# First full kernel: layernorm, per-key-softmax attention and a top-2 mixture of experts in two passes, with hand-placed semaphores

A Trainium2 kernel in raw Bass, reviewed for correctness before it was run.

## The reference

~~~python
import numpy as np
import jax
import jax.numpy as jnp
def _softmax(x, axis=-1):
    return jax.nn.softmax(x, axis=axis)
def _gelu(x):
    return jax.nn.gelu(x, approximate=True)
def _silu(x):
    return jax.nn.silu(x)
def _sigmoid(x):
    return jax.nn.sigmoid(x)
def _layernorm(x, axis=-1, eps=1e-05):
    m = jnp.mean(x, axis=axis, keepdims=True)
    v = jnp.var(x, axis=axis, keepdims=True)
    return (x - m) / jnp.sqrt(v + eps)
def _scatter_add(tgt, idx, src, axis=0):
    return tgt.at[idx].add(src)
def _segment_sum(src, seg, n):
    return jax.ops.segment_sum(src, seg, n)
kernel_name = 'mk_prb_d1_jaxref_r8_77c25b'
def setup_inputs(seed: int=0):
    np.random.seed(seed)
    _w = jnp.asarray
    def _L0_attn_setup():
        import math
        import jax, jax.numpy as jnp
        import numpy as np
        B, L, D, H, DK = (4, 128, 128, 16, 64)
        key = jax.random.key(seed)
        ks = jax.random.split(key, 9)
        s = 0.02
        return {'source': jax.random.normal(ks[0], (B, L, D), dtype=jnp.float32), 'Wq': jax.random.normal(ks[1], (H, D, DK), dtype=jnp.float32) * s, 'bq': jax.random.normal(ks[2], (H, DK), dtype=jnp.float32) * s, 'Wk': jax.random.normal(ks[3], (H, D, DK), dtype=jnp.float32) * s, 'bk': jax.random.normal(ks[4], (H, DK), dtype=jnp.float32) * s, 'Wv': jax.random.normal(ks[5], (H, D, DK), dtype=jnp.float32) * s, 'bv': jax.random.normal(ks[6], (H, DK), dtype=jnp.float32) * s, 'Wc': jax.random.normal(ks[7], (H * DK, D), dtype=jnp.float32) * s, 'bc': jax.random.normal(ks[8], (D,), dtype=jnp.float32) * s}
    _L0_attn_in = _L0_attn_setup()
    def _L0_ffn_setup():
        import jax, jax.numpy as jnp
        import numpy as np
        E = 8
        TOP_K = 2
        ROUTE_SCALE = 1.0
        ALPHA = 1.702
        LIMIT = 7.0
        D = 128
        F = 128
        B, S = (2, 128)
        def swiglu(h):
            g = jnp.minimum(h[..., ::2], LIMIT)
            l = jnp.clip(h[..., 1::2], -LIMIT, LIMIT)
            return g * jax.nn.sigmoid(ALPHA * g) * (l + 1.0)
        if __name__ == '__main__':
            out = reference(**setup_inputs())
            print(out.shape, out.dtype)
        key = jax.random.key(seed)
        ks = jax.random.split(key, 16)
        sd = 1.0 / np.sqrt(D)
        sf = 1.0 / np.sqrt(F)
        return {'x': jax.random.normal(ks[0], (B, S, D), jnp.float32), 'gate_w': jax.random.normal(ks[1], (E, D), jnp.float32) * sd, 'gate_b': jax.random.normal(ks[2], (E,), jnp.float32) * 0.01, 'w1': jax.random.normal(ks[3], (E, 2 * F, D), jnp.float32) * sd, 'b1': jax.random.normal(ks[4], (E, 2 * F), jnp.float32) * 0.01, 'w3': jax.random.normal(ks[5], (E, 2 * F, D), jnp.float32) * sd, 'b3': jax.random.normal(ks[6], (E, 2 * F), jnp.float32) * 0.01, 'w2': jax.random.normal(ks[7], (E, D, F), jnp.float32) * sf, 'b2': jax.random.normal(ks[8], (E, D), jnp.float32) * 0.01, 'sw1': jax.random.normal(ks[9], (2 * F, D), jnp.float32) * sd, 'sb1': jax.random.normal(ks[10], (2 * F,), jnp.float32) * 0.01, 'sw3': jax.random.normal(ks[11], (2 * F, D), jnp.float32) * sd, 'sb3': jax.random.normal(ks[12], (2 * F,), jnp.float32) * 0.01, 'sw2': jax.random.normal(ks[13], (D, F), jnp.float32) * sf, 'sb2': jax.random.normal(ks[14], (D,), jnp.float32) * 0.01}
    _L0_ffn_in = _L0_ffn_setup()
    _d = {'L0_attn_source': _L0_attn_in['source'], 'L0_attn_Wq': _L0_attn_in['Wq'], 'L0_attn_bq': _L0_attn_in['bq'], 'L0_attn_Wk': _L0_attn_in['Wk'], 'L0_attn_bk': _L0_attn_in['bk'], 'L0_attn_Wv': _L0_attn_in['Wv'], 'L0_attn_bv': _L0_attn_in['bv'], 'L0_attn_Wc': _L0_attn_in['Wc'], 'L0_attn_bc': _L0_attn_in['bc'], 'L0_ffn_gate_w': _L0_ffn_in['gate_w'], 'L0_ffn_gate_b': _L0_ffn_in['gate_b'], 'L0_ffn_w1': _L0_ffn_in['w1'], 'L0_ffn_b1': _L0_ffn_in['b1'], 'L0_ffn_w3': _L0_ffn_in['w3'], 'L0_ffn_b3': _L0_ffn_in['b3'], 'L0_ffn_w2': _L0_ffn_in['w2'], 'L0_ffn_b2': _L0_ffn_in['b2'], 'L0_ffn_sw1': _L0_ffn_in['sw1'], 'L0_ffn_sb1': _L0_ffn_in['sb1'], 'L0_ffn_sw3': _L0_ffn_in['sw3'], 'L0_ffn_sb3': _L0_ffn_in['sb3'], 'L0_ffn_sw2': _L0_ffn_in['sw2'], 'L0_ffn_sb2': _L0_ffn_in['sb2']}
    _x0 = _d['L0_attn_source']
    _d['L0_attn_source'] = jax.random.normal(jax.random.fold_in(jax.random.key(seed), 1), (32, 256, 128), dtype=_x0.dtype)
    del _x0
    return _d
def reference(L0_attn_source, L0_attn_Wq, L0_attn_bq, L0_attn_Wk, L0_attn_bk, L0_attn_Wv, L0_attn_bv, L0_attn_Wc, L0_attn_bc, L0_ffn_gate_w, L0_ffn_gate_b, L0_ffn_w1, L0_ffn_b1, L0_ffn_w3, L0_ffn_b3, L0_ffn_w2, L0_ffn_b2, L0_ffn_sw1, L0_ffn_sb1, L0_ffn_sw3, L0_ffn_sb3, L0_ffn_sw2, L0_ffn_sb2):
    def _L0_attn_ref(source, Wq, bq, Wk, bk, Wv, bv, Wc, bc):
        import math
        import jax, jax.numpy as jnp
        import numpy as np
        B, L, D, H, DK = (4, 128, 128, 16, 64)
        Ln = source.shape[1]
        dk = Wq.shape[-1]
        q = jnp.einsum('bld,hdk->bhlk', source, Wq) + bq[None, :, None, :]
        k = jnp.einsum('bld,hdk->bhlk', source, Wk) + bk[None, :, None, :]
        v = jnp.einsum('bld,hdk->bhlk', source, Wv) + bv[None, :, None, :]
        scores = jnp.einsum('bhqd,bhkd->bhqk', q, k) / math.sqrt(dk)
        mask = jnp.triu(jnp.full((Ln, Ln), -jnp.inf, dtype=scores.dtype), k=1)
        attn = jax.nn.softmax(scores + mask, axis=2)
        out = jnp.einsum('bhqk,bhkd->bhqd', attn, v)
        heads = out.transpose(0, 2, 1, 3).reshape(out.shape[0], Ln, -1)
        return heads @ Wc + bc
    def _L0_ffn_ref(x, gate_w, gate_b, w1, b1, w3, b3, w2, b2, sw1, sb1, sw3, sb3, sw2, sb2):
        import jax, jax.numpy as jnp
        import numpy as np
        E = 8
        TOP_K = 2
        ROUTE_SCALE = 1.0
        ALPHA = 1.702
        LIMIT = 7.0
        D = 128
        F = 128
        B, S = (2, 128)
        def swiglu(h):
            g = jnp.minimum(h[..., ::2], LIMIT)
            l = jnp.clip(h[..., 1::2], -LIMIT, LIMIT)
            return g * jax.nn.sigmoid(ALPHA * g) * (l + 1.0)
        if __name__ == '__main__':
            out = reference(**setup_inputs())
            print(out.shape, out.dtype)
        inp_shape = x.shape
        xt = x.reshape(-1, D)
        logits = xt @ gate_w.T
        scores = jax.nn.softmax(logits.astype(jnp.float32), axis=-1)
        biased = scores + gate_b.astype(jnp.float32)
        idx = jax.lax.top_k(biased, TOP_K)[1]
        weights = (jnp.take_along_axis(scores, idx, axis=-1) * ROUTE_SCALE).astype(x.dtype)
        cw = jnp.sum(jax.nn.one_hot(idx, E, dtype=x.dtype) * weights[..., None], axis=1)
        h1 = jnp.einsum('td,efd->etf', xt, w1) + b1[:, None, :]
        h3 = jnp.einsum('td,efd->etf', xt, w3) + b3[:, None, :]
        a = swiglu(h1 * h3)
        y = jnp.einsum('etf,edf->etd', a, w2) + b2[:, None, :]
        routed = jnp.einsum('te,etd->td', cw, y)
        sh = swiglu((xt @ sw1.T + sb1) * (xt @ sw3.T + sb3))
        shared = sh @ sw2.T + sb2
        return (routed + shared).reshape(inp_shape)
    x = L0_attn_source
    xn = _layernorm(x, axis=-1)
    x = x + _L0_attn_ref(xn, L0_attn_Wq, L0_attn_bq, L0_attn_Wk, L0_attn_bk, L0_attn_Wv, L0_attn_bv, L0_attn_Wc, L0_attn_bc) + _L0_ffn_ref(xn, L0_ffn_gate_w, L0_ffn_gate_b, L0_ffn_w1, L0_ffn_b1, L0_ffn_w3, L0_ffn_b3, L0_ffn_w2, L0_ffn_b2, L0_ffn_sw1, L0_ffn_sb1, L0_ffn_sw3, L0_ffn_sb3, L0_ffn_sw2, L0_ffn_sb2)
    return x
_drawn_inputs = setup_inputs
def setup_inputs(seed=0):
    import zlib
    import numpy as np
    out = dict(_drawn_inputs(seed))
    spreads = {}
    factors = {'L0_attn_Wq': 8.0,
     'L0_attn_bq': 64.0,
     'L0_attn_Wk': 8.0,
     'L0_attn_bk': 8.0,
     'L0_attn_Wv': 3.716,
     'L0_attn_bv': 4.507,
     'L0_attn_Wc': 2.904,
     'L0_attn_bc': 3.936,
     'L0_ffn_b1': 8.0,
     'L0_ffn_b3': 8.0,
     'L0_ffn_b2': 23.99,
     'L0_ffn_sb1': 6.761,
     'L0_ffn_sb3': 7.356,
     'L0_ffn_sb2': 8.0}
    for name, (base, spread) in spreads.items():
        noise = np.random.default_rng([zlib.crc32(name.encode()), seed]).standard_normal(out[name].shape)
        drawn = base * np.exp(spread * noise) if base else spread * noise
        out[name] = jnp.asarray(drawn.astype(out[name].dtype))
    for name, factor in factors.items():
        out[name] = (out[name] * factor).astype(out[name].dtype)
    return out
~~~

## The kernel

A first version; none has passed the check yet.

The kernel first brings the weights into transposed, split form. It normalises and transposes all tokens once, saves them to DRAM, and computes the routing for every token. A second pass takes one sequence at a time and interleaves eight head pairs with eighteen expert units, accumulating both branches into one PSUM bank. Float32r matmuls on high and low halves keep near-fp32 accuracy. Five engines run their own loops, with semaphore targets computed from the trip number.

~~~python
from contextlib import ExitStack
import concourse.bass as bass
from concourse import mybir
ALU = mybir.AluOpType
ACT = mybir.ActivationFunctionType
AX = mybir.AxisListType
F32 = mybir.dt.float32
F32R = mybir.dt.float32r
P = 128
H, DK = 16, 64
PAIRS = H // 2
E = 8
LIMIT = 7.0
ALPHA = 1.702
EPS = 1e-5
MASKED = -1e30
GROUP = 4
def causal_cols(kt, L):
    return L - P * kt
def build(nc, source, Wq, bq, Wk, bk, Wv, bv, Wc, bc, gate_w, gate_b, w1, b1, w3, b3, w2, b2,
          sw1, sb1, sw3, sb3, sw2, sb2, out):
    B, L, D = source.shape
    assert D == P and L == 2 * P
    KT = L // P
    TILES = B * KT
    GROUPS = TILES // GROUP
    NE = E + 1
    SCALE = float(DK) ** -0.5
    QCOLS = [causal_cols(kt, L) for kt in range(KT)]
    QOFF = [sum(QCOLS[:kt]) for kt in range(KT)]
    SW = sum(QCOLS)
    SMALL = 17
    ROUTED = 19
    x_rows = source.rearrange("b l d -> (b l) d")
    out_rows = out.rearrange("b l d -> (b l) d")
    xnT_dram = nc.dram_tensor("xnT_dram", (B, P, 2 * L), F32).ap()
    ctx = ExitStack()
    with ctx:
        def sb(name, shape, dt=F32):
            return ctx.enter_context(nc.sbuf_tensor(name, shape, dt))
        def ps(name):
            return ctx.enter_context(nc.psum_tensor(name, [P, 512], F32))
        def sem(name):
            return ctx.enter_context(nc.semaphore(name))
        ident = sb("ident", [P, P])
        mask = sb("mask", [P, L])
        ones2 = sb("ones2", [P, P], F32R)
        wqkv = [sb(f"wqkv{part}", [P, 3, H * DK], F32R) for part in range(2)]
        w13 = [sb(f"w13{part}", [P, NE, 4 * P], F32R) for part in range(2)]
        w2T = sb("w2T", [P, NE, P])
        wc = sb("wc", [P, PAIRS, P])
        gateT = [sb(f"gateT{part}", [P, E], F32R) for part in range(2)]
        b13 = sb("b13", [P, NE, 4 * P], F32R)
        bvr = sb("bvr", [P, H * DK], F32R)
        bqk = sb("bqk", [P, 2, PAIRS])
        gate_bb = sb("gate_bb", [P, E])
        out_bias = sb("out_bias", [P, 3, P])
        b2_bb = sb("b2_bb", [P, E, P])
        bias_raw = sb("bias_raw", [P, NE, 2, 2 * P])
        bv_raw = sb("bv_raw", [P, H * DK])
        raw = sb("raw", [P, 4, 1024])
        xg = sb("xg", [P, 2, GROUP, P])
        stats = sb("stats", [P, 2, GROUP, 6])
        moments = sb("moments", [P, 2, GROUP, 2])
        rstd = sb("rstd", [P, 2, GROUP])
        xnT = [sb(f"xnT{part}", [P, 2, GROUP * P], F32R) for part in range(2)]
        logits = sb("logits", [P, TILES, E])
        gtmp = [sb(f"gtmp{i}", [P, TILES, E]) for i in range(3)]
        gred = sb("gred", [P, TILES])
        gred2 = sb("gred2", [P, TILES])
        rank_key = sb("rank_key", [P, E])
        combine = sb("combine", [P, TILES, NE])
        half_cw = sb("half_cw", [P, 2, KT, NE])
        xT = [sb(f"xT{par}", [P, 2, L], F32R) for par in range(2)]
        xres = [sb(f"xres{par}", [P, KT, P]) for par in range(2)]
        yout = [sb(f"yout{par}", [P, KT, P]) for par in range(2)]
        qk = sb("qk", [P, 2, 2, L])
        masked_s = sb("masked_s", [P, 2, 2, SW])
        probs = sb("probs", [P, 2, 2, SW])
        neg_max = sb("neg_max", [P, 2, 2, KT])
        denom = sb("denom", [P, 2, KT, 2])
        rdenom = sb("rdenom", [P, 2, KT, 2])
        vs = sb("vs", [P, 2, KT, P])
        headsT = sb("headsT", [P, 2, L])
        h1 = sb("h1", [P, 2, 2 * P])
        hgl = sb("hgl", [P, 2, 2 * P])
        gmin = sb("gmin", [P, 2, P])
        lclip = sb("lclip", [P, 2, P])
        lscaled = sb("lscaled", [P, 2, P])
        th = sb("th", [P, 2, P])
        tg = sb("tg", [P, 2, P])
        act_a = sb("act_a", [P, 2, P])
        aT = sb("aT", [P, 2, P])
        p_qk, p_v, p_s0, p_s1, p_o, p_acc, p_h, p_t = [ps(n) for n in
            ("p_qk", "p_v", "p_s0", "p_s1", "p_o", "p_acc", "p_h", "p_t")]
        p_s = [p_s0, p_s1]
        logit_ps = p_v[:, :].rearrange("p (t e) -> p t e", e=E)
        zeroed = sem("zeroed")
        consts = sem("consts")
        raw_qkv_in = sem("raw_qkv_in")
        raw_13_in = [sem(f"raw_13_in{i}") for i in range(2)]
        raw_w2_in = sem("raw_w2_in")
        small_in = sem("small_in")
        wT_done = sem("wT_done")
        wT_evac_hi = sem("wT_evac_hi")
        wT_evac = sem("wT_evac")
        qkv_hi = sem("qkv_hi")
        weights_ready = sem("weights_ready")
        dve_step = sem("dve_step")
        xg_in = [sem(f"xg_in{i}") for i in range(2)]
        stats_done = sem("stats_done")
        moments_done = sem("moments_done")
        var_done = sem("var_done")
        std_done = sem("std_done")
        rstd_done = sem("rstd_done")
        xn_done = sem("xn_done")
        xnT_done = sem("xnT_done")
        xnT_hi = sem("xnT_hi")
        xnT_lo = sem("xnT_lo")
        xnT_stored = [sem(f"xnT_stored{i}") for i in range(2)]
        logits_done = sem("logits_done")
        gate_exp = sem("gate_exp")
        gate_sub = sem("gate_sub")
        routed = sem("routed")
        xT_in = [sem(f"xT_in{i}") for i in range(2)]
        xres_in = [sem(f"xres_in{i}") for i in range(2)]
        resid_done = sem("resid_done")
        out_stored = [sem(f"out_stored{i}") for i in range(2)]
        y_ready = sem("y_ready")
        qk_proj = sem("qk_proj")
        qk_ready = sem("qk_ready")
        scores_done = sem("scores_done")
        masked = sem("masked")
        probs_ready = sem("probs_ready")
        rdenom_done = sem("rdenom_done")
        v_proj = sem("v_proj")
        v_scaled = sem("v_scaled")
        av_done = sem("av_done")
        heads_ready = sem("heads_ready")
        wc_done = sem("wc_done")
        h_done = sem("h_done")
        h1_copied = sem("h1_copied")
        hgl_done = sem("hgl_done")
        g_ready = sem("g_ready")
        l_ready = sem("l_ready")
        l_scaled = sem("l_scaled")
        tanh_done = sem("tanh_done")
        tg_done = sem("tg_done")
        a_ready = sem("a_ready")
        aT_done = sem("aT_done")
        aT_ready = sem("aT_ready")
        y_done = sem("y_done")
        cw_ready = sem("cw_ready")
        b2_step = sem("b2_step")
        waits_apart = sem("waits_apart")
        def apart(eng):
            eng.sem_inc(waits_apart, 1)
        block = ctx.enter_context(nc.Block())
        def w13_raw(e):
            return raw[:, 2 + e % 2, 0:4 * P].rearrange("p (w u d) -> p w u d", w=2, u=2)
        def w2_raw():
            return raw[:, 0:2, :].rearrange("p a b -> p (a b)")[:, 0:NE * P].rearrange("p (e f) -> p e f", e=NE)
        gate_raw = raw[0:E, 1, 896:1024]
        UNITS = [(tt, e) for tt in range(KT) for e in range(NE)]
        STEPS = PAIRS + 2
        NU = len(UNITS)
        def units_of(step):
            return range(min(2 * step, NU), min(2 * step + 2, NU))
        @block.sync
        def _(sp):
            for i, w in enumerate((Wq, Wk, Wv)):
                sp.dma_start(raw[:, i, :].rearrange("p (h k) -> p h k", h=H),
                             w.rearrange("h d k -> d h k")).then_inc(raw_qkv_in, 16)
            small = [
                (wc[:, :, :], Wc.rearrange("(c p) n -> p c n", p=P)),
                (bqk[:, 0, :], bq.rearrange("(c u) k -> (u k) c", u=2)),
                (bqk[:, 1, :], bk.rearrange("(c u) k -> (u k) c", u=2)),
                (gate_bb[:, :], gate_b.rearrange("(a e) -> a e", a=1).to_broadcast([P, E])),
                (out_bias[:, 0, :], bc.rearrange("(a e) -> a e", a=1).to_broadcast([P, P])),
                (out_bias[:, 1, :], sb2.rearrange("(a e) -> a e", a=1).to_broadcast([P, P])),
                (b2_bb[:, :, :].rearrange("p e d -> p (e d)"),
                 b2.rearrange("(a e) d -> a (e d)", a=1).to_broadcast([P, E * P])),
            ]
            for row in (0, 32):
                small += [
                    (bv_raw[row:row + 1, :], bv.rearrange("(a h) k -> a (h k)", a=1)),
                    (bias_raw[row:row + 1, 0:E, 0, :], b1.rearrange("(a e) f -> a e f", a=1)),
                    (bias_raw[row:row + 1, 0:E, 1, :], b3.rearrange("(a e) f -> a e f", a=1)),
                    (bias_raw[row:row + 1, E, 0, :], sb1.rearrange("(a f) -> a f", a=1)),
                    (bias_raw[row:row + 1, E, 1, :], sb3.rearrange("(a f) -> a f", a=1)),
                ]
            bqk_t = bqk[:, 0, :].tensor
            for dst, src in small:
                sp.dma_start(dst, src, allow_slow_non_contiguous=dst.tensor is bqk_t).then_inc(small_in, 16)
            assert len(small) == SMALL
            for e in range(NE):
                if e == 0:
                    sp.wait_ge(weights_ready, 1)
                if e >= 2:
                    sp.wait_ge(wT_done, e - 1)
                for i, w in enumerate((w1[e], w3[e]) if e < E else (sw1, sw3)):
                    sp.dma_start(w13_raw(e)[:, i], w.rearrange("(u p) d -> p u d", p=P)).then_inc(raw_13_in[e % 2], 16)
            sp.wait_ge(weights_ready, 1)
            sp.dma_start(w2_raw()[:, 0:E, :], w2.rearrange("e d f -> d e f")).then_inc(raw_w2_in, 16)
            sp.dma_start(w2_raw()[:, E, :], sw2).then_inc(raw_w2_in, 16)
            sp.dma_start(gate_raw, gate_w).then_inc(raw_w2_in, 16)
            def load_x(g, par):
                sp.dma_start(xg[:, par], x_rows[bass.ds(g * GROUP * P, GROUP * P)]
                             .rearrange("(t p) d -> p t d", p=P)).then_inc(xg_in[par], 16)
            def store_xnT(g, par):
                sp.wait_ge(xnT_lo, g + 1)
                apart(sp)
                for part in range(2):
                    dst = xnT_dram[bass.ds(g * (GROUP // KT), GROUP // KT)].rearrange("s p (a l) -> p s a l", a=2)[:, :, part]
                    sp.dma_start(dst, xnT[part][:, par].bitcast(F32).rearrange("p (s l) -> p s l", l=L)).then_inc(xnT_stored[par], 16)
            load_x(0, 0)
            load_x(1, 1)
            with sp.Fori(0, GROUPS // 2 - 1) as i:
                for par in range(2):
                    sp.wait_ge(xnT_done, 2 * i + par + 1)
                    apart(sp)
                    load_x(2 * i + par + 2, par)
                    store_xnT(2 * i + par, par)
            store_xnT(GROUPS - 2, 0)
            store_xnT(GROUPS - 1, 1)
            for par in range(2):
                sp.wait_ge(xnT_stored[par], 16 * GROUPS)
            def load_seq(i, par):
                b = 2 * i + par
                sp.dma_start(xT[par][:, :, :].bitcast(F32).rearrange("p a l -> p (a l)"), xnT_dram[bass.ds(b, 1)].rearrange("s p n -> (s p) n")).then_inc(xT_in[par], 16)
                sp.dma_start(xres[par][:, :, :], x_rows[bass.ds(b * L, L)].rearrange("(t p) d -> p t d", p=P)).then_inc(xres_in[par], 16)
            def store_seq(i, par):
                b = 2 * i + par
                sp.wait_ge(y_ready, b + 1)
                apart(sp)
                sp.dma_start(out_rows[bass.ds(b * L, L)].rearrange("(t p) d -> p t d", p=P),
                             yout[par][:, :, :]).then_inc(out_stored[par], 16)
            load_seq(0, 0)
            load_seq(0, 1)
            with sp.Fori(1, B // 2) as i:
                for par in range(2):
                    sp.wait_ge(y_ready, 2 * i + par - 1)
                    apart(sp)
                    sp.wait_ge(wc_done, PAIRS * (2 * i + par - 1))
                    apart(sp)
                    load_seq(i, par)
                    store_seq(i - 1, par)
            for par in range(2):
                store_seq(B // 2 - 1, par)
            for par in range(2):
                sp.wait_ge(out_stored[par], 16 * (B // 2))
        @block.gpsimd
        def _(pool):
            pool.memset(ident[:, :], 0.0).then_inc(zeroed, 1)
            pool.memset(mask[:, :], 0.0).then_inc(zeroed, 1)
            pool.memset(ones2[:, :].bitcast(F32), 0.0).then_inc(zeroed, 1)
            pool.memset(b13[:, :, :].bitcast(F32), 0.0).then_inc(zeroed, 1)
            pool.memset(bvr[:, :].bitcast(F32), 0.0).then_inc(zeroed, 1)
            for e in range(E):
                pool.memset(rank_key[:, e:e + 1], float(E - e)).then_inc(zeroed, 1)
            pool.memset(combine[:, :, :].rearrange("p t e -> p (t e)"), 1.0).then_inc(zeroed, 1)
            pool.wait_ge(zeroed, 6 + E)
            pool.affine_select(out=ident[:, :], in_=ident[:, :], compare_op=ALU.not_equal, fill=1.0, base=0,
                               pattern=[[-1, P]], channel_multiplier=1).then_inc(consts, 1)
            pool.affine_select(out=mask[:, 0:P], in_=mask[:, 0:P], compare_op=ALU.is_ge, fill=MASKED, base=0,
                               pattern=[[1, P]], channel_multiplier=-1).then_inc(consts, 1)
            for n, row in enumerate((0, 32)):
                pool.wait_ge(consts, 2 + n)
                pool.memset(ones2[row:row + 1, :].bitcast(F32), 1.0).then_inc(consts, 1)
            def residual(i, par):
                b = 2 * i + par
                pool.wait_ge(xres_in[par], 16 * (i + 1))
                pool.tensor_tensor(xres[par][:, :, :], xres[par][:, :, :],
                                   out_bias[:, 2, :].unsqueeze(1).to_broadcast([P, KT, P]), ALU.add).then_inc(resid_done, 1)
            def weights_of_seq(i, par):
                b = 2 * i + par
                if not (isinstance(i, int) and i == 0):
                    pool.wait_ge(y_ready, b - 1)
                pool.tensor_copy(half_cw[:, par, :, :], combine[:, bass.ds(b * KT, KT), :]).then_inc(cw_ready, 1)
            pool.wait_ge(weights_ready, 2)
            pool.wait_ge(routed, ROUTED)
            for par in range(2):
                weights_of_seq(0, par)
                residual(0, par)
            with pool.Fori(1, B // 2) as i:
                for par in range(2):
                    weights_of_seq(i, par)
                    residual(i, par)
        @block.scalar
        def _(act):
            act.wait_ge(raw_qkv_in, 48)
            for i in range(3):
                act.activation(wqkv[0][:, i, :], raw[:, i, :], ACT.Copy).then_inc(qkv_hi, 1)
            for e in range(NE):
                act.wait_ge(wT_done, e + 1)
                for w in range(2):
                    act.activation(w13[0][:, e, 2 * P * w:2 * P * (w + 1)].rearrange("p (two j) -> p two j", two=2),
                                   p_s[e % 2][:, 2 * P * w:2 * P * (w + 1)].rearrange("p (j two) -> p two j", two=2),
                                   ACT.Copy).then_inc(wT_evac_hi, 1)
            for k, bank in enumerate((p_o, p_h, p_t)):
                n = min(4, NE - 4 * k)
                act.wait_ge(wT_done, NE + k + 1)
                act.activation(w2T[:, 4 * k:4 * k + n, :].rearrange("p e d -> p (e d)"), bank[:, 0:n * P],
                               ACT.Copy, scale=0.5).then_inc(weights_ready, 1)
            act.activation(gateT[0][:, :], p_t[:, P:P + E], ACT.Copy).then_inc(wT_evac_hi, 1)
            def first_pass(g, par, first=False):
                act.wait_ge(var_done, g + 1)
                act.activation(rstd[:, par, :], rstd[:, par, :], ACT.Sqrt).then_inc(std_done, 1)
                act.wait_ge(xnT_done, g + 1)
                if not first:
                    act.wait_ge(xnT_stored[par], 16 * (g - par))
                act.activation(xnT[0][:, par, :], p_s[par][:, :], ACT.Copy).then_inc(xnT_hi, 1)
            for par in range(2):
                first_pass(par, par, first=True)
            with act.Fori(1, GROUPS // 2) as i:
                for par in range(2):
                    first_pass(2 * i + par, par)
            act.wait_ge(gate_sub, 2)
            act.activation(gtmp[0][:, :, :], gtmp[0][:, :, :], ACT.Exp).then_inc(gate_exp, 1)
            def qk_evac(b, p):
                act.wait_ge(qk_proj, PAIRS * b + p + 1)
                for j in range(2):
                    ins = act.activation(qk[:, p % 2, j, :], p_qk[:, j * L:(j + 1) * L], ACT.Identity,
                                         bias=bqk[:, j, p:p + 1])
                ins.then_inc(qk_ready, 1)
            def exps(b, p, first):
                if not (first and p < 2):
                    act.wait_ge(av_done, PAIRS * b + p - 1)
                    act.wait_ge(rdenom_done, PAIRS * b + p - 1)
                for hh in range(2):
                    act.wait_ge(masked, 2 * (PAIRS * b + p) + hh + 1)
                    for kt in range(KT):
                        cols = slice(QOFF[kt], QOFF[kt] + QCOLS[kt])
                        ins = act.activation(probs[:, p % 2, hh, cols], masked_s[:, p % 2, hh, cols], ACT.Exp,
                                             bias=neg_max[:, p % 2, hh, kt:kt + 1], scale=-1.0,
                                             accum_out=denom[:, p % 2, kt, hh:hh + 1])
                ins.then_inc(probs_ready, 1)
            def heads_evac(b, p, first):
                act.wait_ge(av_done, PAIRS * b + p + 1)
                if not (first and p < 2):
                    act.wait_ge(wc_done, PAIRS * b + p - 1)
                act.activation(headsT[:, p % 2, :], p_o[:, 0:L], ACT.Copy).then_inc(heads_ready, 1)
            def copy_h1(b, u, first):
                act.wait_ge(h_done, NU * b + u + 1)
                if not (first and u < 2):
                    act.wait_ge(hgl_done, NU * b + u - 1)
                act.activation(h1[:, u % 2, :], p_h[:, 0:2 * P], ACT.Copy).then_inc(h1_copied, 1)
            def tanh(b, u, first):
                act.wait_ge(g_ready, NU * b + u + 1)
                if not (first and u < 2):
                    act.wait_ge(tg_done, NU * b + u - 1)
                act.activation(th[:, u % 2, :], gmin[:, u % 2, :], ACT.Tanh, scale=ALPHA / 2).then_inc(tanh_done, 1)
            def evac_aT(b, u, first):
                act.wait_ge(aT_done, NU * b + u + 1)
                if not (first and u < 2):
                    act.wait_ge(y_done, NU * b + u - 1)
                act.activation(aT[:, u % 2, :], p_t[:, 0:P], ACT.Copy).then_inc(aT_ready, 1)
            def sequence(i, par, first):
                b = 2 * i + par
                qk_evac(b, 0)
                for s in range(STEPS):
                    if s < PAIRS:
                        exps(b, s, first)
                    for u in units_of(s):
                        copy_h1(b, u, first)
                        tanh(b, u, first)
                        evac_aT(b, u, first)
                    if s + 1 < PAIRS:
                        qk_evac(b, s + 1)
                    if 1 <= s <= PAIRS:
                        heads_evac(b, s - 1, first)
            for par in range(2):
                sequence(0, par, par == 0)
            with act.Fori(1, B // 2) as i:
                for par in range(2):
                    sequence(i, par, False)
        @block.tensor
        def _(pe):
            def three(dst, stat, mov, start, stop, **kw):
                pe.matmul(dst, stat[0], mov[0], start=start, stop=False, **kw)
                pe.matmul(dst, stat[1], mov[0], start=False, stop=False, **kw)
                return pe.matmul(dst, stat[0], mov[1], start=False, stop=stop, **kw)
            pe.wait_ge(consts, 4)
            for e in range(NE):
                pe.wait_ge(raw_13_in[e % 2], 32 * (e // 2 + 1))
                if e >= 2:
                    pe.wait_ge(wT_evac, e - 1)
                for w in range(2):
                    for u in range(2):
                        ins = pe.transpose(p_s[e % 2][:, (2 * w + u) * P:(2 * w + u + 1) * P], w13_raw(e)[:, w, u, :], ident[:, :])
                ins.then_inc(wT_done, 1)
            pe.wait_ge(raw_w2_in, 48)
            for k, bank in enumerate((p_o, p_h, p_t)):
                for e in range(4 * k, min(4 * k + 4, NE)):
                    ins = pe.transpose(bank[:, (e % 4) * P:(e % 4 + 1) * P], w2_raw()[:, e, :], ident[:, :])
                if k == 2:
                    ins = pe.transpose(p_t[:, P:P + E], gate_raw, ident[0:E, 0:E])
                ins.then_inc(wT_done, 1)
            def transposes(g, par, first=False):
                pe.wait_ge(xn_done, g + 1)
                if not first:
                    pe.wait_ge(xnT_lo, g - 1)
                for t in range(GROUP):
                    ins = pe.transpose(p_s[par][:, t * P:(t + 1) * P], xg[:, par, t, :], ident[:, :])
                ins.then_inc(xnT_done, 1)
            def gate(g, par):
                pe.wait_ge(xnT_lo, g + 1)
                for t in range(GROUP):
                    cols = slice(t * P, (t + 1) * P)
                    ins = three(logit_ps[:, bass.ds(g * GROUP + t, 1), :].rearrange("p a e -> p (a e)"),
                                [xnT[k][:, par, cols] for k in range(2)], [gateT[k][:, :] for k in range(2)],
                                start=True, stop=True, skip_group_check=True)
                ins.then_inc(logits_done, 1)
            pe.wait_ge(weights_ready, 6)
            transposes(0, 0, first=True)
            transposes(1, 1, first=True)
            gate(0, 0)
            with pe.Fori(1, GROUPS // 2) as i:
                transposes(2 * i, 0)
                gate(2 * i - 1, 1)
                transposes(2 * i + 1, 1)
                gate(2 * i, 0)
            gate(GROUPS - 1, 1)
            def project_qk(b, i, p, par):
                if p == 0:
                    pe.wait_ge(xT_in[par], 16 * (i + 1))
                if not (isinstance(b, int) and b == 0 and p == 0):
                    pe.wait_ge(qk_ready, PAIRS * b + p)
                for j in range(2):
                    ins = three(p_qk[:, j * L:(j + 1) * L], [w[:, j, p * P:(p + 1) * P] for w in wqkv],
                                [xT[par][:, k, :] for k in range(2)], start=True, stop=True)
                ins.then_inc(qk_proj, 1)
            def scores(b, p, first):
                pe.wait_ge(qk_ready, PAIRS * b + p + 1)
                for hh in range(2):
                    if not (first and p == 0):
                        pe.wait_ge(masked, 2 * (PAIRS * b + p) + hh - 1)
                    rows = slice(DK * hh, DK * (hh + 1))
                    for kt in range(KT):
                        ins = pe.matmul(p_s[hh][:, QOFF[kt]:QOFF[kt] + QCOLS[kt]],
                                        qk[rows, p % 2, 1, kt * P:(kt + 1) * P], qk[rows, p % 2, 0, kt * P:L],
                                        start=True, stop=True, skip_group_check=True)
                    ins.then_inc(scores_done, 1)
            def project_v(b, g, par):
                if not (isinstance(b, int) and b == 0 and g == 0):
                    pe.wait_ge(v_scaled, PAIRS * b + 2 * g)
                else:
                    pe.wait_ge(gate_sub, 1)
                cols = slice(g * 2 * P, (g + 1) * 2 * P)
                for kt in range(KT):
                    dst = p_v[:, kt * 2 * P:(kt + 1) * 2 * P]
                    three(dst, [xT[par][:, k, kt * P:(kt + 1) * P] for k in range(2)],
                          [w[:, 2, cols] for w in wqkv], start=True, stop=False)
                    ins = pe.matmul(dst, ones2[:, :], bvr[:, cols], start=False, stop=True)
                ins.then_inc(v_proj, 1)
            def values(b, p):
                pe.wait_ge(v_scaled, PAIRS * b + p + 1)
                if not (isinstance(b, int) and b == 0 and p == 0):
                    pe.wait_ge(heads_ready, PAIRS * b + p)
                for kt in range(KT):
                    for hh in range(2):
                        rows = slice(DK * hh, DK * (hh + 1))
                        ins = pe.matmul(p_o[rows, kt * P:L], vs[:, p % 2, kt, rows],
                                        probs[:, p % 2, hh, QOFF[kt]:QOFF[kt] + QCOLS[kt]],
                                        start=(kt == 0), stop=(kt == KT - 1), skip_group_check=True)
                ins.then_inc(av_done, 1)
            def out_projection(b, p, last):
                pe.wait_ge(heads_ready, PAIRS * b + p + 1)
                for tt in range(KT):
                    ins = pe.matmul(p_acc[:, tt * P:(tt + 1) * P], headsT[:, p % 2, tt * P:(tt + 1) * P], wc[:, p, :],
                                    start=False, stop=last and tt == KT - 1, skip_group_check=True)
                ins.then_inc(wc_done, 1)
            def expert_in(b, u, par):
                tt, e = UNITS[u]
                if not (isinstance(b, int) and b == 0 and u == 0):
                    pe.wait_ge(hgl_done, NU * b + u)
                three(p_h[:, :], [xT[par][:, k, tt * P:(tt + 1) * P] for k in range(2)],
                      [w[:, e, :] for w in w13], start=True, stop=False)
                pe.matmul(p_h[:, :], ones2[:, :], b13[:, e, :], start=False, stop=True).then_inc(h_done, 1)
            def expert_turn(b, u):
                pe.wait_ge(a_ready, NU * b + u + 1)
                if not (isinstance(b, int) and b == 0 and u == 0):
                    pe.wait_ge(aT_ready, NU * b + u)
                pe.transpose(p_t[:, 0:P], act_a[:, u % 2, :], ident[:, :]).then_inc(aT_done, 1)
            def expert_out(b, u, first):
                tt, e = UNITS[u]
                pe.wait_ge(aT_ready, NU * b + u + 1)
                if u == 0 and not (isinstance(b, int) and b == 0):
                    pe.wait_ge(y_ready, b)
                pe.matmul(p_acc[:, tt * P:(tt + 1) * P], aT[:, u % 2, :], w2T[:, e, :], start=(u == 0), stop=False,
                          skip_group_check=True).then_inc(y_done, 1)
            def sequence(i, par, first):
                b = 2 * i + par
                project_qk(b, i, 0, par)
                for s in range(STEPS):
                    if s < PAIRS:
                        scores(b, s, first)
                        if s % 2 == 0:
                            project_v(b, s // 2, par)
                    for u in units_of(s):
                        expert_in(b, u, par)
                        expert_turn(b, u)
                        expert_out(b, u, first)
                    if s + 1 < PAIRS:
                        project_qk(b, i, s + 1, par)
                    if 1 <= s <= PAIRS:
                        values(b, s - 1)
                    if s >= 2:
                        out_projection(b, s - 2, s == STEPS - 1)
            for par in range(2):
                sequence(0, par, par == 0)
            with pe.Fori(1, B // 2) as i:
                for par in range(2):
                    sequence(i, par, False)
        @block.vector
        def _(dve):
            for i in range(3):
                dve.wait_ge(qkv_hi, i + 1)
                ins = dve.tensor_tensor(wqkv[1][:, i, :], raw[:, i, :], wqkv[0][:, i, :].bitcast(F32), ALU.subtract)
            ins.then_inc(weights_ready, 1)
            dve.wait_ge(small_in, 16 * SMALL)
            dve.wait_ge(zeroed, 6 + E)
            dve.wait_ge(consts, 4)
            n = 0
            for w in range(2):
                src = bias_raw[:, :, w, :].rearrange("p e (j two) -> p e two j", two=2)
                dst = b13[:, :, 2 * P * w:2 * P * (w + 1)].rearrange("p e (two j) -> p e two j", two=2)
                for e in range(NE):
                    for row in (0, 32):
                        dve.tensor_copy(dst[row:row + 1, e], src[row:row + 1, e]).then_inc(dve_step, 1)
                        n += 1
            for row in (0, 32):
                dve.tensor_copy(bvr[row:row + 1, :], bv_raw[row:row + 1, :]).then_inc(dve_step, 1)
                n += 1
            dve.wait_ge(dve_step, n)
            for w in range(2):
                src = bias_raw[32:33, :, w, :].rearrange("p e (j two) -> p e two j", two=2)
                dst = b13[32:33, :, 2 * P * w:2 * P * (w + 1)].rearrange("p e (two j) -> p e two j", two=2)
                for e in range(NE):
                    dve.tensor_tensor(dst[:, e], src[:, e], dst[:, e].bitcast(F32), ALU.subtract)
            dve.tensor_tensor(bvr[32:33, :], bv_raw[32:33, :], bvr[32:33, :].bitcast(F32), ALU.subtract)
            dve.tensor_tensor(out_bias[:, 2, :], out_bias[:, 0, :], out_bias[:, 1, :], ALU.add).then_inc(weights_ready, 1)
            for e in range(NE):
                dve.wait_ge(wT_evac_hi, 2 * e + 2)
                for w in range(2):
                    def halves(t):
                        return t[:, 2 * P * w:2 * P * (w + 1)].rearrange("p (two j) -> p two j", two=2)
                    ins = dve.tensor_tensor(halves(w13[1][:, e]), p_s[e % 2][:, 2 * P * w:2 * P * (w + 1)].rearrange("p (j two) -> p two j", two=2),
                                            halves(w13[0][:, e]).bitcast(F32), ALU.subtract)
                ins.then_inc(wT_evac, 1)
            dve.wait_ge(wT_evac_hi, 2 * NE + 1)
            dve.tensor_tensor(gateT[1][:, :], p_t[:, P:P + E], gateT[0][:, :].bitcast(F32), ALU.subtract).then_inc(weights_ready, 1)
            def first_pass(g, i, par, first=False):
                dve.wait_ge(xg_in[par], 16 * (i + 1))
                for t in range(GROUP):
                    ins = dve.bn_stats(stats[:, par, t, :], xg[:, par, t, :])
                ins.then_inc(stats_done, 1)
                dve.wait_ge(stats_done, g + 1)
                apart(dve)
                for t in range(GROUP):
                    ins = dve.bn_aggr(moments[:, par, t, :], stats[:, par, t, :])
                ins.then_inc(moments_done, 1)
                dve.wait_ge(moments_done, g + 1)
                dve.tensor_scalar(rstd[:, par, :], moments[:, par, :, 1], EPS, None, ALU.add).then_inc(var_done, 1)
                dve.wait_ge(std_done, g + 1)
                dve.reciprocal(rstd[:, par, :], rstd[:, par, :]).then_inc(rstd_done, 1)
                dve.wait_ge(rstd_done, g + 1)
                for t in range(GROUP):
                    ins = dve.tensor_scalar(xg[:, par, t, :], xg[:, par, t, :], moments[:, par, t, 0:1], rstd[:, par, t:t + 1],
                                            ALU.subtract, ALU.mult)
                ins.then_inc(xn_done, 1)
                dve.wait_ge(xnT_hi, g + 1)
                if not first:
                    dve.wait_ge(logits_done, g - 1)
                dve.tensor_tensor(xnT[1][:, par, :], p_s[par][:, :], xnT[0][:, par, :].bitcast(F32), ALU.subtract).then_inc(xnT_lo, 1)
            for par in range(2):
                first_pass(par, 0, par, first=True)
            with dve.Fori(1, GROUPS // 2) as i:
                for par in range(2):
                    first_pass(2 * i + par, i, par)
            k = [0]
            def then(ins):
                k[0] += 1
                ins.then_inc(routed, 1)
                dve.wait_ge(routed, k[0])
            def per_expert(t):
                return t[:, :].unsqueeze(2).to_broadcast([P, TILES, E])
            ex, biased, hit = gtmp
            dve.wait_ge(logits_done, GROUPS)
            dve.tensor_copy(logits[:, :, :], logit_ps).then_inc(gate_sub, 1)
            dve.wait_ge(gate_sub, 1)
            then(dve.tensor_reduce(gred[:, :], logits[:, :, :], AX.X, ALU.max))
            dve.tensor_tensor(ex[:, :, :], logits[:, :, :], per_expert(gred), ALU.subtract).then_inc(gate_sub, 1)
            dve.wait_ge(gate_exp, 1)
            then(dve.tensor_reduce(gred[:, :], ex[:, :, :], AX.X, ALU.add))
            then(dve.reciprocal(gred2[:, :], gred[:, :]))
            then(dve.tensor_tensor(logits[:, :, :], ex[:, :, :], per_expert(gred2), ALU.mult))
            then(dve.tensor_tensor(biased[:, :, :], logits[:, :, :], gate_bb[:, :].unsqueeze(1).to_broadcast([P, TILES, E]), ALU.add))
            keys = rank_key[:, :].unsqueeze(1).to_broadcast([P, TILES, E])
            for choice in range(2):
                then(dve.tensor_reduce(gred[:, :], biased[:, :, :], AX.X, ALU.max))
                then(dve.tensor_tensor(hit[:, :, :], biased[:, :, :], per_expert(gred), ALU.is_equal))
                then(dve.tensor_tensor(hit[:, :, :], hit[:, :, :], keys, ALU.mult))
                then(dve.tensor_reduce(gred[:, :], hit[:, :, :], AX.X, ALU.max))
                then(dve.tensor_tensor(ex[:, :, :] if choice else hit[:, :, :], keys, per_expert(gred), ALU.is_equal))
                if choice == 0:
                    then(dve.tensor_tensor(combine[:, :, 0:E], hit[:, :, :], logits[:, :, :], ALU.mult))
                    then(dve.scalar_tensor_tensor(out=biased[:, :, :], in0=hit[:, :, :], scalar=MASKED, in1=biased[:, :, :],
                                                  op0=ALU.mult, op1=ALU.add))
            then(dve.tensor_tensor(ex[:, :, :], ex[:, :, :], logits[:, :, :], ALU.mult))
            then(dve.tensor_tensor(combine[:, :, 0:E], combine[:, :, 0:E], ex[:, :, :], ALU.add))
            assert k[0] == ROUTED, k[0]
            def mask_and_max(b, p, first):
                if not (first and p < 2):
                    dve.wait_ge(probs_ready, PAIRS * b + p - 1)
                for hh in range(2):
                    dve.wait_ge(scores_done, 2 * (PAIRS * b + p) + hh + 1)
                    apart(dve)
                    for kt in range(KT):
                        cols = slice(QOFF[kt], QOFF[kt] + QCOLS[kt])
                        ins = dve.tensor_tensor_reduce(out=masked_s[:, p % 2, hh, cols], in0=p_s[hh][:, cols],
                                                       in1=mask[:, 0:QCOLS[kt]], scale=-SCALE, scalar=-MASKED,
                                                       op0=ALU.add, op1=ALU.min, accum_out=neg_max[:, p % 2, hh, kt:kt + 1])
                    ins.then_inc(masked, 1)
            def scale_values(b, p, first):
                dve.wait_ge(probs_ready, PAIRS * b + p + 1)
                dve.reciprocal(rdenom[:, p % 2], denom[:, p % 2]).then_inc(rdenom_done, 1)
                dve.wait_ge(rdenom_done, PAIRS * b + p + 1)
                dve.wait_ge(v_proj, PAIRS // 2 * b + p // 2 + 1)
                if not (first and p < 2):
                    dve.wait_ge(av_done, PAIRS * b + p - 1)
                dve.tensor_tensor(vs[:, p % 2].rearrange("p t (h k) -> p t h k", h=2),
                                  p_v[:, :].rearrange("p (t h k) -> p t h k", t=KT, h=4)[:, :, 2 * (p % 2):2 * (p % 2) + 2, :],
                                  rdenom[:, p % 2].unsqueeze(3).to_broadcast([P, KT, 2, DK]), ALU.mult).then_inc(v_scaled, 1)
            def expert(b, u, par, first):
                tt, e = UNITS[u]
                n = NU * b + u
                q = u % 2
                dve.wait_ge(h1_copied, n + 1)
                if not (first and u < 2):
                    dve.wait_ge(a_ready, n - 1)
                dve.tensor_tensor(hgl[:, q, :], p_h[:, 2 * P:4 * P], h1[:, q, :], ALU.mult).then_inc(hgl_done, 1)
                dve.wait_ge(hgl_done, n + 1)
                dve.tensor_scalar(gmin[:, q, :], hgl[:, q, 0:P], LIMIT, None, ALU.min).then_inc(g_ready, 1)
                dve.tensor_scalar(lclip[:, q, :], hgl[:, q, P:2 * P], LIMIT, -LIMIT, ALU.min, ALU.max).then_inc(l_ready, 1)
                dve.wait_ge(l_ready, n + 1)
                if u == 0:
                    dve.wait_ge(cw_ready, b + 1)
                dve.tensor_scalar(lscaled[:, q, :], lclip[:, q, :], 1.0, half_cw[:, par, tt, e:e + 1], ALU.add, ALU.mult).then_inc(l_scaled, 1)
                dve.wait_ge(tanh_done, n + 1)
                dve.scalar_tensor_tensor(out=tg[:, q, :], in0=th[:, q, :], scalar=1.0, in1=gmin[:, q, :],
                                         op0=ALU.add, op1=ALU.mult).then_inc(tg_done, 1)
                dve.wait_ge(tg_done, n + 1)
                dve.wait_ge(l_scaled, n + 1)
                if not (first and u < 2):
                    dve.wait_ge(aT_done, n - 1)
                dve.tensor_tensor(act_a[:, q, :], tg[:, q, :], lscaled[:, q, :], ALU.mult).then_inc(a_ready, 1)
            def finish(b, i, par, first):
                dve.wait_ge(wc_done, PAIRS * (b + 1))
                dve.wait_ge(resid_done, b + 1)
                if not (isinstance(i, int) and i == 0):
                    dve.wait_ge(out_stored[par], 16 * i)
                dve.tensor_tensor(yout[par][:, :, :], p_acc[:, 0:L].rearrange("p (t d) -> p t d", t=KT), xres[par][:, :, :],
                                  ALU.add).then_inc(b2_step, 1)
                for e in range(E):
                    dve.wait_ge(b2_step, E * b + e + 1)
                    for tt in range(KT):
                        ins = dve.scalar_tensor_tensor(out=yout[par][:, tt, :], in0=b2_bb[:, e, :], scalar=half_cw[:, par, tt, e:e + 1],
                                                       in1=yout[par][:, tt, :], op0=ALU.mult, op1=ALU.add)
                    ins.then_inc(b2_step, 1) if e < E - 1 else ins.then_inc(y_ready, 1)
            def sequence(i, par, first):
                b = 2 * i + par
                for s in range(STEPS):
                    if s < PAIRS:
                        mask_and_max(b, s, first)
                    for u in units_of(s):
                        expert(b, u, par, first)
                    if s < PAIRS:
                        scale_values(b, s, first)
                finish(b, i, par, first)
            for par in range(2):
                sequence(0, par, par == 0)
            with dve.Fori(1, B // 2) as i:
                for par in range(2):
                    sequence(i, par, False)
_INS = ["source", "Wq", "bq", "Wk", "bk", "Wv", "bv", "Wc", "bc"], ["gate_w", "gate_b", "w1", "b1", "w3", "b3", "w2", "b2",
        "sw1", "sb1", "sw3", "sb3", "sw2", "sb2"]
def kernel(**inputs):
    import numpy as np
    import concourse.bacc as bacc
    from concourse.bass_utils import run_bass_kernel_spmd
    nc = bacc.Bacc("TRN2", target_bir_lowering=False, num_devices=1)
    names = [f"L0_attn_{n}" for n in _INS[0]] + [f"L0_ffn_{n}" for n in _INS[1]]
    arrays = {f"in_{n}": np.ascontiguousarray(inputs[n]) for n in names}
    args = [nc.dram_tensor(n, a.shape, F32, kind="ExternalInput").ap() for n, a in arrays.items()]
    out = nc.dram_tensor("out_0", arrays["in_L0_attn_source"].shape, F32, kind="ExternalOutput").ap()
    build(nc, *args, out)
    return run_bass_kernel_spmd(nc, [arrays], core_ids=[0]).results[0]["out_0"]
~~~

## The check

The check is the build for the chip, then a run in the instruction-level simulator with its race detector on. The run must end, and the outputs must be finite and agree with the reference within bounds. The ways it can end:

A. it passes
B. a data race: two accesses to the same memory (SBUF, PSUM or DRAM) that nothing orders, a PSUM bank conflict among them
C. a semaphore race: a wait that different increments can meet, or an increment or clear that is not ordered with a wait and can change what the wait sees
D. deadlock or hang: instructions wait on each other for ever, whether the build finds the cycle, the simulator stops, or the run times out
E. NaN or inf turns up in an output or on the way
F. wrong values: finite, but they differ from the reference by more than the check allows
G. a read of memory that was never written or still holds another tile's data, or an access out of bounds
H. the build refuses the kernel: no space, an operand or instruction that the hardware rules do not allow, or a check of the builder such as low-precision accumulation
I. the chip stops the program with an error

## The review, before the run

**Space.** The SBUF tensors sum to about 203,200 bytes per partition, against roughly 208 KiB (212,992) usable. Eight PSUM tensors of 512 fp32 take all eight banks. Fewer than 100 semaphores are used.

**Weight setup.**
- `raw[:, 2]` is reloaded only after `weights_ready` 1, which follows all qkv subtractions. Later `w13_raw` slots wait on `wT_done`.
- `zeroed` reaches 14 = 6+E. `consts` reaches 4, `small_in` 17×16, and `weights_ready` 6.
- `weights_ready` is raised by two engines. ACT's first raise needs `wT_done` 10, hence `wT_evac` 7, which DVE raises after its second raise. DVE's last raise follows `wT_evac_hi` 19. The raises are totally ordered, so the pool's wait for 2 is unambiguous.

**First pass.**
- Each group's store raises `xnT_stored[par]` by 32. ACT waits for `16 * (g - par)`, which is 32 times the earlier groups of that parity. SP's final wait is 256 = 8×32.
- PE order is T0 T1 G0 | T2 G1 T3 G2. `xnT_done` g+1 therefore covers gate(g-2) before ACT overwrites `xnT[0]`. DVE covers `xnT[1]` through `logits_done` g-1 and `xnT_hi`.
- `xg` is reloaded after `xnT_done`.
- `routed`: 5 + 7 + 5 + 2 = 19 = `ROUTED`.

**PSUM banks in pass two.**
- `p_qk`: ACT evacuates, and PE waits `qk_ready`.
- `p_s[hh]`: PE waits `masked` at `2 * (PAIRS * b + p) + hh - 1`, exactly the previous pair's same head. The first use follows gate(15), which waited `xnT_lo` 16.
- `p_v`: the first write waits `gate_sub` 1, later ones `v_scaled` at 8b+2g.
- `p_h`: ACT reads the left half. DVE reads the right half only after `h1_copied`. PE waits `hgl_done`.
- `p_o` and `p_t` are released by `heads_ready` and `aT_ready`.
- `p_acc`: the `u == 0` matmul has `start=True`, which clears the written bits of the whole bank (the Trainium skill, "PSUM — Partial Sum Buffer"). The first write to columns 128:256 at step 2 therefore overwrites, and later ones add. PE waits `y_ready` b before the next clear.
- `values`: the two heads start separate partition quadrants, so their clears do not collide. `kt=1` adds on columns 128:256.

**Double buffers.** `probs`, `vs`, `masked_s`, `denom`, `headsT`, `h1`, `th`, `act_a` and `aT` each wait for the consumer two uses back. `qk` has no explicit wait, but `qk_proj` for p follows `scores(p-1)` on PE. `xT`, `xres`, `half_cw` and `yout` wait on `y_ready` or `out_stored`.

**Same-engine reads after writes.** DVE waits on `hgl_done`, `l_ready`, `l_scaled`, `tg_done` and `rdenom_done`. `gmin` into `tg` is covered through `tanh_done`. In `finish`, `b2_step` rises 8 per sequence and matches `E * b + e + 1`.

**Deadlock.** At step s, ACT's `exps` needs `values(s-2)`, which PE issues at step s-1. That needs `v_scaled(s-2)` from DVE step s-2. `qk_evac(s+1)` needs only PE step s. `finish(b-1)` needs `wc_done` 8b, all issued before PE reaches sequence b's experts. No cycle appears.

**Values.** Softmax runs over queries with keys on partitions, and the mask keeps j ≥ p. With scale -1/8 and a minimum, `neg_max` is minus the maximum. Masked entries become 1.25e29 and their exponential is 0. Even/odd columns are deinterleaved in weights and biases alike. The 0.5 in `w2T` cancels `(tanh+1)`, and the b2 terms use the unhalved weight. `combine[..., 8]` stays 1 for the shared expert. Bias rows 0 and 32 hold the high and low parts.

**Uninitialised reads.** Only rows 0 and 32 of `bias_raw` are read. `b13`, `bvr` and `ones2` are zeroed first.

**Least trust.** The builder's view of float32r operands filled through `.bitcast(F32)` (`ones2`, `xT`) cannot be settled from the code. Neither can the identity test `dst.tensor is bqk_t`. `waits_apart` is raised by SP and DVE without order, but nothing waits on it. A near-tie in top-2 could flip a token; the missing low×low product is so small that this should be very rare.

Chances: A 0.63, B 0.07, C 0.03, D 0.04, E 0.02, F 0.07, G 0.02, H 0.11, I 0.01.

Forecast: A

## The result

The version passed the check.

## Why

The version passed, so the simulator saw no unordered access, no stalled engine and no value outside the bounds. No earlier try and no run with a part removed is shown. Every "would have broken" below is reasoned from the code and not run.

**`p_acc`, the bank shared by both branches.**
- The only clear per sequence is `start=(u == 0)` in `expert_out`, at step 0. The Trainium skill, "PSUM — Partial Sum Buffer", states that such a matmul clears the written bits of the whole bank over its quadrants.
- Columns 128:256 are first written by `out_projection` at step 2. Their bits are clear, so that write overwrites stale data, and later writes add.
- With `start=(e == 0)`, unit 9 (tt = 1, e = 0) would clear the bank again in step 4. It would overwrite the out-projection sums in columns 128:256, and the next write to columns 0:128 would replace the sum there. The result would be finite but wrong.
- Between sequences, `pe.wait_ge(y_ready, b)` holds the clear until `finish` has read the bank.

**`p_s[hh]`, written by PE and read by DVE.**
- Pair p−1, head hh is increment number 2(8b+p−1)+hh+1, which equals `2 * (PAIRS * b + p) + hh - 1`, the value PE waits for.
- One less would name a read too early, yet the order would still hold by another path. Before these scores PE has waited for `aT_ready` of units that ACT evacuates after its `exps` waited for `masked` of both heads of the previous pair.

**Two readers of one bank.** ACT and DVE both read `p_h`, both read `p_s` during setup and the first pass, and both read `p_t` for the gate weights. DVE starts only after `h1_copied`, `wT_evac_hi` or `xnT_hi`, and ACT's next read waits for a PE write that itself waits for DVE's read, so the two reads never overlap.

**The DRAM round trip.**
- Each store makes two DMAs, so `xnT_stored[par]` rises by 32 per group.
- ACT waits `16 * (g - par)`, which is 16·2i = 32i, all earlier stores of that parity.
- SP waits `16 * GROUPS` = 256 = 8·32 on both semaphores before the first `load_seq`. A final wait of 128, counting 16 per group, would not by itself have covered the stores of groups 14 and 15; the earlier stores are also covered by ACT's waits.

**`weights_ready`, raised by two engines.** DVE's first two raises come before ACT's first, through `wT_evac`. DVE's last follows ACT's three, through `wT_evac_hi` at `2 * NE + 1`. Every value therefore has one meaning.

**`qk`, with no wait of its own.** ACT writes slot p % 2 after `qk_proj` for p. PE issues that projection after `scores(p-1)`, hence after `scores(p-2)`, the slot's last reader. PE order protects it, and ACT's own earlier waits on `masked` in `exps` give the same order.

**No cycle.** In steps 0 to 7 PE, ACT and DVE start with the same pair (`scores`, `exps`, `mask_and_max`), and in steps 0 to 8 all three take the same two units in the same order. One unit runs `expert_in`, `copy_h1`, `hgl`, `tanh`, `act_a`, `expert_turn`, `evac_aT`, `expert_out`, each waiting on an earlier stage of the unit or on an earlier unit. Unit 0 also waits for `cw_ready` from Pool and, from the second sequence on, for `y_ready` of the sequence before. `values(s-2)`, which `exps(s)` needs, is issued by PE in step s−1.

**Values.**
- `tensor_tensor_reduce` with scale −1/8 and `min` yields minus the maximum over queries. `scale=-1.0` in the exponential restores the sign.
- The reciprocal is folded into `vs`, because the softmax runs over queries and each key has its own denominator.
- The 0.5 in `w2T` turns tanh + 1 into the sigmoid. `half_cw` holds full weights despite its name, so the b2 terms in `finish` are right.

**Not settled.** The error margin and the bounds are not shown. The cost of the dropped low×low product is unmeasured, and so is how close any token came to a different top-2 choice. One pass does not show that every wait is needed.

## On a chip

The skill pages on ScalarE give fitted tables with measured errors up to 165 ULP for exp and 58 for sqrt, and a loose generation budget for sqrt. Nothing shown says whether the simulator reproduces those tables, so a chip run could still shift values or flip a near-tied expert. Timing on the chip is likewise not run.

## The review in hindsight

The forecast was right. What supported it was turning waits into numbers: the `masked` target matched to the previous pair's same head, `xnT_stored` counted at 32 per group with 256 at the end, and the two-engine raises of `weights_ready` put into one order. The single clear of `p_acc` was also followed to its first write of columns 128:256, a place where a shared bank can go wrong.

There is a real gap. Under "Deadlock" only the attention chain and `finish` are traced. The expert chain, in which PE, ACT and DVE hand each unit back and forth seven times, is not walked, although it holds the most cross-engine waits per step. It is free of cycles, but the review does not show that.

The doubts left open under "Least trust", the `.bitcast(F32)` fills and the `dst.tensor is bqk_t` test, were fairly marked as beyond the code. The pass shows that the build accepts the first and that the second causes no refusal.

## What to carry to other kernels

When two accumulations share a PSUM bank, find every matmul with a start flag and follow the cleared bits to the first later write of each column range, since the clear covers the whole bank over the quadrants that the matmul writes. Write out each semaphore as increments per trip times trips, and set that against every wait, above all where one step issues two DMAs or two engines raise one semaphore. Where a double buffer has no wait of its own, name the engine order that protects it. Trace each chain of hand-offs between engines, and the waits that join the chains, before ruling out a deadlock.
